# A change to a kernel

A Trainium2 kernel in raw Bass. Each change is traced through the code before it is run; then its result is given, and at the end why.

## The inputs

From the reference program:

~~~python
kernel_name = 'mk_vit_tower_cls_d1_tok_img2048_r4_17b37c'
~~~

The reference program's inputs, by name, type and shape:

~~~text
x: float32 [8, 256, 64, 2]
cls_tok: float32 [1, 1, 512]
L0_tok_log_dt: float32 [256]
L0_tok_log_w_real: float32 [256, 64]
L0_tok_w_imag: float32 [256, 64]
L0_attn_w_qkv: float32 [512, 6144]
L0_attn_w_o: float32 [2048, 512]
L0_ffn_Wq: float32 [512, 512]
L0_ffn_keys: float32 [4, 128, 2, 64]
L0_ffn_e_down: float32 [4096, 512]
L0_ffn_e_up: float32 [4096, 512]
~~~

## The kernel

This version passes the check below. Parts that the changes do not touch are left out, as marked.

~~~python
import math
from contextlib import ExitStack
import concourse.bass as bass
from concourse import mybir
F32 = mybir.dt.float32
F32R = mybir.dt.float32r
I32 = mybir.dt.int32
U32 = mybir.dt.uint32
ALU = mybir.AluOpType
ACT = mybir.ActivationFunctionType
AX = mybir.AxisListType
P = 128
B = 8
NCH = 256
NST = 64
# ... lines 16 to 23 left out
GRP = 512
NG = TR // GRP
GROUPS = [(g * GRP, GRP) for g in range(NG)] + [(TR, B)]
# ... lines 27 to 32 left out
        self.eng, self.sem, self.n = eng, sem, 0
    def link(self, instruction):
        self.n += 1
        instruction.then_inc(self.sem, 1)
        self.eng.wait_ge(self.sem, self.n)
# ... lines 38 to 52 left out
def wide(ap, shape):
    return ap.to_broadcast(list(shape))
def mixer_factors(nc, x, cls_tok, log_dt, log_w_real, w_imag, k, m):
# ... lines 56 to 58 left out
    with ExitStack() as ctx:
        sb = lambda n, s, d=F32: ctx.enter_context(nc.sbuf_tensor(n, s, d))
        sem = signals(nc, ctx)
        Y = sb("a_logs", [P, 2 + HN])
        WI = sb("a_wimag", [P, HN])
        X = sb("a_x", [P, 2, B, NST, 2])
# ... lines 65 to 116 left out
        def _(sp):
# ... lines 118 to 122 left out
            for g in range(2):
                sp.dma_start(X[:, g].rearrange("p c n r -> p c (n r)"),
# ... lines 125 to 127 left out
        def _(pool):
# ... lines 129 to 139 left out
            pool.tensor_copy(k["HT"][:, :, TR:T], wide(CLS[:, :, None], [P, DC, B])).then_inc(consts, 1)
            pool.wait_ge(consts, 6)
        @blk.vector
        def _(dve):
# ... lines 144 to 180 left out
            for g in range(2):
                dve.tensor_copy(DUP[:, g], wide(ANG[:, 0, g * NST:(g + 1) * NST][:, :, None], [P, NST, 2])).then_inc(dup_ready, 1)
                dve.tensor_copy(DUP[:, 2 + g], wide(DR[:, g * NST:(g + 1) * NST][:, :, None], [P, NST, 2])).then_inc(dup_ready, 1)
# ... lines 184 to 214 left out
            for g in range(2):
                xr, xi = X[:, g, :, :, 0], X[:, g, :, :, 1]
                b_r, b_i = wide(BR[:, g][:, None, :], [P, B, NST]), wide(BI[:, g][:, None, :], [P, B, NST])
# ... lines 218 to 223 left out
            for g in range(2):
# ... lines 225 to 227 left out
                cr, ci = wide(CR[:, g][:, :, None, :], s), wide(CI[:, g][:, :, None, :], s)
                p_r, p_i, np_r = (wide(t[:, :, g][:, None, :, :], s) for t in (PR, PI, NPR))
# ... lines 230 to 278 left out
def mixer_tokens(nc, k, m):
# ... lines 280 to 283 left out
    with ExitStack() as ctx:
        sb = lambda n, s, d=F32: ctx.enter_context(nc.sbuf_tensor(n, s, d))
        sem = signals(nc, ctx)
# ... lines 287 to 306 left out
        def _(pool):
            def argument(j, done, h0):
                pool.wait_ge(summed, done)
                s = [P, CPC, P]
                pool.tensor_tensor(Z[:, j], wide(m["decay"][:, bass.ds(h0, CPC)][:, :, None], s),
                                   wide(m["iota"][:, None, :], s), ALU.mult).then_inc(decay_arg, 1)
            def turn(j, n, h0):
                pool.wait_ge(powers, n)
                s = [P, CPC, P]
                pool.tensor_tensor(A[:, j % AS], wide(m["turn"][:, bass.ds(h0, CPC)][:, :, None], s),
                                   wide(m["iota"][:, None, :], s), ALU.mult).then_inc(pool_turns, 1)
# ... lines 318 to 349 left out
        def _(dve):
            for j in range(QUARTER // 2, QUARTER):
                s = [P, CPC, P]
                dve.tensor_tensor(Z[:, j], wide(m["decay"][:, j * CPC:(j + 1) * CPC][:, :, None], s),
                                  wide(m["iota"][:, None, :], s), ALU.mult).then_inc(first_args, 1)
            with dve.Fori(0, 2) as hf:
# ... lines 356 to 364 left out
                for j in range(SLOTS + 2):
                    if j < SLOTS:
                        s = [P, CPC, P]
                        n = hf * (SLOTS + len(DVE_TURNS)) + j + sum(x < j for x in DVE_TURNS)
                        if j in DVE_TURNS:
                            dve.wait_ge(powers, hf * SLOTS + j + 1)
                            dve.tensor_tensor(A[:, j % AS], wide(m["turn"][:, bass.ds(hf * HALF + j * CPC, CPC)][:, :, None], s),
                                              wide(m["iota"][:, None, :], s), ALU.mult).then_inc(turn_chain, 1)
# ... lines 373 to 406 left out
def layernorm(nc, k, groups, XH, XL, tag, at, cls_copy=None, spread=False, beside=None):
    HT, PS = k["HT"], k["PS"]
    NGR = len(groups)
    XCS = 3
    with ExitStack() as ctx:
        sb = lambda n, s, d=F32: ctx.enter_context(nc.sbuf_tensor(tag + n, s, d))
        sem = signals(nc, ctx, tag)
        XC = sb("n_centred", [P, XCS, DC, GRP])
        SQ = sb("n_squares", [P, 2, DC, GRP])
        VE = sb("n_var", [P, 2, GRP])
        RS = sb("n_rstd", [P, 2, GRP])
        RT = sb("n_newton", [P, 2, GRP])
# ... lines 419 to 426 left out
        act_chain = sem("n_act_chain")
        normed = sem("n_normed")
        highs = sem("n_highs")
        lows = sem("n_lows")
        zeroed = sem("n_zeroed")
        if spread:
            XW = sb("n_spread", [P, DC, P // 32, 32])
        blk = ctx.enter_context(nc.Block())
        def result(j):
            n = groups[j][1]
            if spread and n < P:
                return XW[:, :, :, :].rearrange("p a j c -> p a (j c)"), slice(at[j], at[j] + P)
            return XC[:, j % XCS, :, 0:n], slice(at[j], at[j] + n)
        if beside:
            @blk.sync
            def _(sp):
                beside.sync(sp)
        @blk.tensor
        def _(pe):
            for j in range(NGR + 1):
                if j < NGR:
                    c0, n = groups[j]
                    if j >= 2:
                        pe.wait_ge(centred, j - 1)
                    for a in range(DC):
                        last = pe.matmul(PS[:, j % 2, 0:n], k["mean_w"][:, :], HT[:, a, c0:c0 + n],
                                         start=a == 0, stop=a == DC - 1)
                    last.then_inc(means, 1)
                if j >= 1:
                    i = j - 1
                    n = groups[i][1]
                    pe.wait_ge(squares, i + 1)
                    if i >= 2:
                        pe.wait_ge(var_eps, i - 1)
                    for a in range(DC):
                        last = pe.matmul(PS[:, 2 + i % 2, 0:n], k["mean_w"][:, :], SQ[:, i % 2, a, 0:n],
                                         start=a == 0, stop=a == DC - 1)
                    last.then_inc(variances, 1)
                if j == 1 and beside:
                    beside.tensor(pe)
        @blk.vector
        def _(dve):
            link = Chain(dve, dve_chain).link
            def centre(j):
                c0, n = groups[j]
                dve.wait_ge(means, j + 1)
                if j >= XCS:
                    dve.wait_ge(lows, j - XCS + 1)
                dve.tensor_tensor(XC[:, j % XCS, :, 0:n], HT[:, :, c0:c0 + n],
                                  wide(PS[:, j % 2, 0:n][:, None, :], [P, DC, n]), ALU.subtract).then_inc(centred, 1)
            def scale(j):
                c0, n = groups[j]
                ve, rs, rt = VE[:, j % 2, 0:n], RS[:, j % 2, 0:n], RT[:, j % 2, 0:n]
                dve.wait_ge(variances, j + 1)
                dve.tensor_scalar(ve, PS[:, 2 + j % 2, 0:n], EPS, None, ALU.add).then_inc(var_eps, 1)
                dve.wait_ge(guess_sq, j + 1)
                link(dve.tensor_tensor(rt, rt, ve, ALU.mult))
                link(dve.tensor_scalar(rt, rt, -0.5, 1.5, ALU.mult, ALU.add))
                link(dve.tensor_tensor(rs, rs, rt, ALU.mult))
                if spread and n < P:
                    dve.wait_ge(zeroed, 1)
                    for q in range(P // 32):
                        last = dve.tensor_tensor(XW[:, :, q, 0:n], XC[:, j % XCS, :, 0:n], wide(rs[:, None, :], [P, DC, n]), ALU.mult)
                    last.then_inc(normed, 1)
                else:
                    dve.tensor_tensor(XC[:, j % XCS, :, 0:n], XC[:, j % XCS, :, 0:n], wide(rs[:, None, :], [P, DC, n]),
                                      ALU.mult).then_inc(normed, 1)
                if c0 == TR and cls_copy is not None:
                    dve.wait_ge(normed, j + 1)
                    link(dve.tensor_copy(cls_copy, wide(XC[:, j % XCS, :, 0:1], [P, DC, P])))
            for j in range(NGR + 1):
                if j < NGR:
                    centre(j)
                if j >= 1:
                    scale(j - 1)
                if j == 1 and beside:
                    beside.vector(dve)
        @blk.scalar
        def _(act):
            def high(j):
# ... lines 507 to 519 stand in the diff
                act.activation(rs, ve, ACT.Ln).then_inc(act_chain, 1)
                act.wait_ge(act_chain, 2 * j + 1)
                act.activation(rs, rs, ACT.Exp, scale=-0.5).then_inc(act_chain, 1)
                act.wait_ge(act_chain, 2 * j + 2)
                act.activation(rt, rs, ACT.Square).then_inc(guess_sq, 1)
                if j == 0 and beside:
                    beside.scalar(act)
            high(NGR - 1)
        @blk.gpsimd
        def _(pool):
            if spread:
                pool.memset(XW[:, :, :, :], 0.0).then_inc(zeroed, 1)
            for j in range(NGR):
                x, c = result(j)
                pool.wait_ge(highs, j + 1)
                pool.tensor_tensor(XL[:, :, c], x, XH[:, :, c].bitcast(F32), ALU.subtract).then_inc(lows, 1)
                if j == 0 and beside:
                    beside.gpsimd(pool)
            pool.wait_ge(lows, NGR)
class ClassQueryWeights:
    def __init__(self, nc, ctx, w_qkv):
        self.w_qkv = w_qkv
        self.wq = ctx.enter_context(nc.sbuf_tensor("c_wq", [P, DC, HEADS * DH], F32))
        self.loaded = signals(nc, ctx)("c_load_q")
    def sync(self, sp):
        sp.dma_start(self.wq[:, :, :], self.w_qkv[:, 0:HEADS * DH].rearrange("(a p) n -> p a n", p=P)).then_inc(self.loaded, 16)
    def tensor(self, pe):
        pass
    def scalar(self, act):
        pass
    def vector(self, dve):
        pass
    def gpsimd(self, pool):
        pass
def class_rows(nc, w_qkv, k, XB, wq):
    XH, XL, PS = k["XH"], k["XL"], k["PS"]
    HD = HEADS * DH
    with ExitStack() as ctx:
        sb = lambda n, s, d=F32: ctx.enter_context(nc.sbuf_tensor(n, s, d))
        sem = signals(nc, ctx)
        WQ = wq.wq
        WK = sb("c_wk", [P, DC, HD])
        UQ = sb("c_u", [P, DC, P])
        UQH = sb("c_uh", [P, DC, P], F32R)
        UQL = sb("c_ul", [P, DC, P], F32R)
        SC = sb("c_scores", [P, 2, NCH + 2])
        MX = sb("c_max", [P, 2])
        RC = sb("c_sum", [P, 2])
        load_k = sem("c_load_k")
        q_ready = sem("c_q_ready")
        dve_chain = sem("c_dve_chain")
        u_high = sem("c_u_high")
        u_ready = sem("c_u_ready")
        scored = sem("c_scored")
        scores_in = sem("c_scores_in")
        shifted = sem("c_shifted")
        exps = sem("c_exps")
        probs = sem("c_probs")
        highs = sem("c_highs")
        lows = sem("c_lows")
        blk = ctx.enter_context(nc.Block())
        @blk.sync
        def _(sp):
            sp.dma_start(WK[:, :, :], w_qkv[:, HD:2 * HD].rearrange("(a p) n -> p a n", p=P)).then_inc(load_k, 16)
        @blk.tensor
        def _(pe):
            pe.wait_ge(wq.loaded, 16)
            for n in range(DC):
                for a in range(DC):
                    last = pe.matmul(PS[:, 4 + n], XB[:, a], WQ[:, a, n * GRP:(n + 1) * GRP], start=a == 0, stop=a == DC - 1)
                last.then_inc(q_ready, 1)
            pe.wait_ge(u_ready, 1)
            for j, (c0, n) in enumerate(GROUPS):
                if j >= 4:
                    pe.wait_ge(scores_in, j - 3)
                split_product(pe, PS[:, j % 4, 0:n], [(UQH[:, a], UQL[:, a], XH[:, a, c0:c0 + n], XL[:, a, c0:c0 + n])
                                                      for a in range(DC)]).then_inc(scored, 1)
        @blk.vector
        def _(dve):
            link = Chain(dve, dve_chain).link
            link(dve.memset(UQ[:, :, :], 0.0))
            dve.wait_ge(load_k, 16)
            for n in range(DC):
                dve.wait_ge(q_ready, n + 1)
                c = slice(n * GRP, (n + 1) * GRP)
                link(dve.tensor_tensor(WK[:, :, c], WK[:, :, c], wide(PS[:, 4 + n][:, None, :], [P, DC, GRP]), ALU.mult))
                link(dve.reduce_sum(UQ[:, :, 4 * n:4 * n + 4], WK[:, :, c].rearrange("p a (h d) -> p a h d", h=4), AX.X))
# ... lines 607 to 612 left out
            link(dve.reduce_max(MX[:, :], SC[:, :, 0:NCH + 1], AX.X))
            dve.tensor_tensor(SC[:, :, 0:NCH + 1], SC[:, :, 0:NCH + 1], wide(MX[:, :, None], [P, 2, NCH + 1]),
                              ALU.subtract).then_inc(shifted, 1)
            dve.wait_ge(exps, 1)
            link(dve.reduce_sum(RC[:, :], SC[:, :, 0:NCH + 1], AX.X))
            link(dve.reciprocal(MX[:, :], RC[:, :]))
            dve.tensor_tensor(SC[:, :, :], SC[:, :, :], wide(MX[:, :, None], [P, 2, NCH + 2]), ALU.mult).then_inc(probs, 1)
# ... lines 620 to 623 left out
        def _(act):
            for j, (c0, n) in enumerate(GROUPS):
# ... lines 626 to 630 left out
                for g in range(NG):
                    r = slice(32 * g, 32 * g + 32)
                    last = act.copy(SC[r, :, NCH:NCH + 2], wide(PS[r, j % 4, 2 * g:2 * g + 2][:, :, None], [32, 2, 2]))
# ... lines 634 to 639 left out
def attention(nc, w_qkv, w_o, k):
# ... lines 641 to 653 left out
    with ExitStack() as ctx:
        sb = lambda n, s, d=F32: ctx.enter_context(nc.sbuf_tensor(n, s, d))
        sem = signals(nc, ctx)
        RAW = sb("t_wraw", [P, 2, D])
        WH = sb("t_wh", [P, 2, 4, D], F32R)
        WL = sb("t_wl", [P, 2, 4, D], F32R)
# ... lines 660 to 678 left out
        RS = sb("t_rowsum", [P, 4])
# ... lines 680 to 725 left out
        def _(pool):
# ... lines 727 to 744 left out
            with pool.Fori(0, ROUNDS) as i:
# ... lines 746 to 753 left out
                for s in range(2):
                    pool.tensor_copy(SEL[:, s], wide(REP[:, bass.ds(2 * i + s, 1)], [P, P])).then_inc(sel_ready, 1)
# ... lines 756 to 762 left out
        def _(act):
# ... lines 764 to 780 left out
            with act.Fori(0, ROUNDS) as i:
# ... lines 782 to 786 left out
                for u in range(UNITS):
# ... lines 788 to 793 left out
                    if u % NG == 0:
                        act.wait_ge(kvc_in, i * 2 + u // NG + 1)
                        act.copy(KH[:, :, NCH:R], wide(KVC[:, u // NG, 0:1][:, :, None], [P, 2, 2]))
# ... lines 797 to 804 left out
                    def exp(t):
                        act.wait_ge(nmax, 4 * n + t + 1)
                        act.wait_ge(epl, 2 * n + 1)
                        act.activation(E[:, t, 0:NCH + 1], PS[:, SB + t, 0:NCH + 1], ACT.Exp, bias=NB[:, t:t + 1],
                                       scale=SCALE, accum_out=RS[:, t:t + 1]).then_inc(exps, 1)
# ... lines 810 to 821 left out
        def _(dve):
            dve.memset(CO[:, :], 0.0).then_inc(class_added, 1)
            with dve.Fori(0, ROUNDS) as i:
# ... lines 825 to 836 left out
                for u in range(UNITS):
# ... lines 838 to 842 left out
                    if u % NG == 0:
                        dve.tensor_tensor(KL[:, :, NCH:R], wide(KVC[:, u // NG, 0:1][:, :, None], [P, 2, 2]), KH[:, :, NCH:R].bitcast(F32), ALU.subtract)
# ... lines 845 to 849 left out
                    def row_max(t):
                        dve.wait_ge(s_done, 4 * n + t + 2)
                        dve.reduce_max(MX[:, t:t + 1], PS[:, SB + t, 0:NCH + 1], AX.X).then_inc(maxed, 1)
                        dve.wait_ge(maxed, 4 * n + t + 1)
                        dve.tensor_scalar(NB[:, t:t + 1], MX[:, t:t + 1], -SCALE, None, ALU.mult).then_inc(nmax, 1)
                    def merge(b):
                        dve.wait_ge(exps, 4 * n + 2 * b + 2 + 4)
                        dve.reciprocal(RC[:, 2 * b:2 * b + 2], RS[:, 2 * b:2 * b + 2]).then_inc(inv, 1)
# ... lines 858 to 934 left out
                    fs = slice(f * P, (f + 1) * P)
                    split_product(pe, PS[:, OUT_BANKS[j % 3]], [(WH[:, s, 3, fs], WL[:, s, 3, fs], v[2 * s], v[2 * s + 1])
                                                                for s in range(2)]).then_inc(wo_done, 1)
                for u in range(UNITS):
                    n = i * UNITS + u
                    s = u // NG
                    if u % NG == 0:
                        pe.wait_ge(wl, i * NP + (NF if s == 0 else NF + 3))
                    if u == 0:
                        pe.wait_ge(hadd, i * OUTS + 1)
                    pe.wait_ge(ql, n + 1)
                    project(u, 0, QB, q_done)
                    pe.wait_ge(kl, n + 1)
                    if u % NG == 0:
                        pe.wait_ge(kvc_in, i * 2 + s + 1)
                    project(u, 1, KB, k_done)
                    if u >= 1:
                        column_sums(u - 1, 0)
                    pe.wait_ge(vs, n + 1)
                    project(u, 2, VB, v_done)
                    if u >= 1:
                        column_sums(u - 1, 1)
                    pe.wait_ge(ql, n + 2)
                    pe.wait_ge(kl, n + 2)
                    if u % NG == NG - 1:
                        pe.wait_ge(wl, i * NP + (NF + 3 if s == 0 else NF + NP))
                        class_product(1 - s)
                    for t in range(4):
                        b = t // 2
                        pe.wait_ge(exps, 4 * n + t + 1)
                        if t == 3 and u % NG == NG - 1:
                            pe.wait_ge(kvr_in, i * 2 + s + 2)
                        split_product(pe, PS[:, SB + t, 0:R], [(QH[:, t * P:(t + 1) * P], QL[:, t * P:(t + 1) * P],
                                                                KH[:, b], KL[:, b])]).then_inc(s_done, 1)
                    if u % NG == NG - 1:
                        class_turn()
                pe.wait_ge(wl, i * NP + NF + 5)
                pe.wait_ge(vs, (i + 1) * UNITS + 1)
                for j in range(OUTS):
                    output(j)
                    if j in SUMS_AFTER:
                        column_sums(UNITS - 1, SUMS_AFTER[j])
                pe.wait_ge(vt, (i + 1) * 2 * UNITS + 1)
                split_product(pe, PS[0:B, CB], [(VTH[:, s, :, NCH], VTL[:, s, :, NCH], WH[:, s, 3], WL[:, s, 3])
                                                for s in range(2)]).then_inc(class_out, 1)
            pe.wait_ge(class_added, ROUNDS + 1)
            pe.wait_ge(hadd, ROUNDS * OUTS + 1)
            for f in range(DC):
                last = pe.transpose(PS[:, QB, f * B:(f + 1) * B], CO[:, f * P:(f + 1) * P], k["ident"][0:B, 0:B])
            last.then_inc(turned_out, 1)
KH_ = 4
NK = 128
TOPK = 8
EXPERTS = 4096
ROWS_IN = EXPERTS // NK
EC = 512
CHUNKS = EXPERTS // EC
RPC = EC // NK
class KeyWeights:
    def __init__(self, nc, ctx, w_q, keys, k, tag):
        sb = lambda n, s, d=F32: ctx.enter_context(nc.sbuf_tensor(tag + n, s, d))
        sem = signals(nc, ctx, tag)
        self.w_q, self.keys, self.k = w_q, keys, k
        self.WR = sb("s_wraw", [P, DC, D])
        self.WH = sb("s_wh", [P, DC, D], F32R)
        self.WL = sb("s_wl", [P, DC, D], F32R)
        self.KR = sb("s_keys", [P, KH_, 2, NST])
        self.KT = sb("s_keys_t", [P, KH_, 2, NK])
        self.load_w, self.load_k = sem("s_load_w"), sem("s_load_k")
        self.w_high, self.w_low = sem("s_w_high"), sem("s_w_low")
        self.zeroed, self.keys_t, self.keys_in = sem("s_keys_zeroed"), sem("s_keys_t_done"), sem("s_keys_in")
    def sync(self, sp):
        sp.dma_start(self.KR[:, :, :, :], self.keys.rearrange("h k j d -> k h j d")).then_inc(self.load_k, 16)
        sp.dma_start(self.WR[:, :, :], self.w_q.rearrange("(a p) n -> p a n", p=P)).then_inc(self.load_w, 16)
    def tensor(self, pe):
        pe.wait_ge(self.load_k, 16)
        for h in range(KH_):
            last = pe.transpose(self.k["PS"][:, 4, h * P:(h + 1) * P], self.KR[:, h].rearrange("p j d -> p (j d)"), self.k["ident"][:, :])
        last.then_inc(self.keys_t, 1)
    def scalar(self, act):
        act.wait_ge(self.load_w, 16)
        act.copy(self.WH[:, :, :], self.WR[:, :, :]).then_inc(self.w_high, 1)
    def vector(self, dve):
        dve.wait_ge(self.zeroed, 1)
        dve.wait_ge(self.keys_t, 1)
        for j in range(2):
            r = slice(j * NST, (j + 1) * NST)
            dve.tensor_copy(self.KT[r, :, j, :], self.k["PS"][r, 4, :].rearrange("p (h k) -> p h k", h=KH_)).then_inc(self.keys_in, 1)
    def gpsimd(self, pool):
        pool.memset(self.KT[:, :, :, :], 0.0).then_inc(self.zeroed, 1)
        pool.wait_ge(self.w_high, 1)
        pool.tensor_tensor(self.WL[:, :, :], self.WR[:, :, :], self.WH[:, :, :].bitcast(F32), ALU.subtract).then_inc(self.w_low, 1)
def key_scores(nc, weights, k, e, groups, tag):
    PS, XH, XL = k["PS"], e["XH"], e["XL"]
    tiles = [(g, t) for g, (c0, n) in enumerate(groups) for t in range(n // P)]
    NGR = len(groups)
    with ExitStack() as ctx:
        sb = lambda n, s, d=F32: ctx.enter_context(nc.sbuf_tensor(tag + n, s, d))
        sem = signals(nc, ctx, tag)
        WH, WL, KT = weights.WH, weights.WL, weights.KT
        QF = sb("s_q", [P, 2, KH_, GRP])
        SF = sb("s_first", [P, 2, KH_, NK])
# ... lines 1037 to 1046 stand in the diff
        blk = ctx.enter_context(nc.Block())
        @blk.gpsimd
        def _(pool):
            pool.memset(e["EXT"][:, :, :], 0.0).then_inc(zeroed, 1)
# ... lines 1051 to 1056 stand in the diff
            pe.wait_ge(weights.keys_in, 2)
            for g, (c0, n) in enumerate(groups):
                for h in range(KH_):
                    if g:
                        pe.wait_ge(q_in, (g - 1) * KH_ + h + 1)
                    split_product(pe, PS[:, h, 0:n], [(WH[:, a, h * P:(h + 1) * P], WL[:, a, h * P:(h + 1) * P],
                                                       XH[:, a, c0:c0 + n], XL[:, a, c0:c0 + n])
                                                      for a in range(DC)]).then_inc(q_done, 1)
                pe.wait_ge(q_in, (g + 1) * KH_)
                for y, (gt, t) in enumerate(tiles):
                    if gt != g:
                        continue
                    if y >= 2:
                        pe.wait_ge(sims_in, y - 1)
                    for h in range(KH_):
                        last = pe.matmul(PS[:, 4 + 2 * (y % 2) + h // 2, (h % 2) * 2 * NK:(h % 2 + 1) * 2 * NK],
                                         QF[:, g % 2, h, t * P:(t + 1) * P], KT[:, h].rearrange("p j k -> p (j k)"),
                                         start=True, stop=True)
                    last.then_inc(sims, 1)
        def sim_rows(y):
            b = 4 + 2 * (y % 2)
            return PS[:, b:b + 2].rearrange("p b (h j k) -> p (b h) j k", h=2, j=2)
        @blk.scalar
        def _(act):
            def queries(g):
                n = groups[g][1]
                for h in range(KH_):
                    act.wait_ge(q_done, g * KH_ + h + 1)
                    act.copy(QF[:, g % 2, h, 0:n], PS[:, h, 0:n]).then_inc(q_in, 1)
            for g in range(NGR):
                queries(g)
                for y, (gt, t) in enumerate(tiles):
                    if gt == g:
                        act.wait_ge(sims, y + 1)
                        if y >= 2:
                            act.wait_ge(sims_read, y - 1)
                        act.copy(SF[:, y % 2], sim_rows(y)[:, :, 0, :])
                        act.copy(e["S2"][:, y], sim_rows(y)[:, :, 1, :]).then_inc(sims_in, 1)
            act.wait_ge(sims_in, len(tiles))
        @blk.vector
# ... lines 1097 to 1102 stand in the diff
                if groups[tiles[y][0]][1] == GRP:
                    dve.tensor_copy(e["S1"][:, y, :, 0:ROWS_IN], SF[:, p, :, 0:ROWS_IN])
                else:
                    for j in range(RPC):
                        r = slice(32 * j, 32 * j + 32)
                        dve.tensor_copy(e["S1C"][r, :, 0:CHUNKS], SF[r, p, :, j:ROWS_IN:RPC])
                for h in range(KH_):
                    dve.max(out=TOP[:, p, h, 1], in_=e["S2"][:, y, h])
                    last = dve.max(out=TOP[:, p, h, 0], in_=SF[:, p, h])
                link(last)
                for h in range(KH_):
# ... lines 1114 to 1133 stand in the diff
    NGR = len(groups)
    NZ = NGR * 2 * ET
    CLASS_AT = {ET: 0, 2 * ET: 1} if len(columns) > NGR else {}
    y_cls = columns[-1][0] // P
    ROUNDS = CHUNKS // 2
    DB, GB, TB, OB = 0, 2, 3, 4
    tiles = [range(c0 // P, (c0 + n) // P) for c0, n in columns]
    assert RPC == ET and NK == P and NZ == 4 * ET
    with ExitStack() as ctx:
        sb = lambda n, s, d=F32: ctx.enter_context(nc.sbuf_tensor(tag + n, s, d))
        sem = signals(nc, ctx, tag)
        DR = sb("down_raw", [P, 2, D])
        UR = sb("up_raw", [P, 2, D])
        DH_ = sb("down_h", [P, 2, ET, DC, P], F32R)
        DL = sb("down_l", [P, 2, ET, DC, P], F32R)
        UH = sb("up_h", [P, 2, ET, D], F32R)
        UL = sb("up_l", [P, 2, ET, D], F32R)
        V = sb("v", [P, 2, GRP // P, KH_, P])
        G = sb("g", [P, 2, GRP // P, P])
        S = sb("silu", [P, 2, GRP])
        WF = sb("w", [P, 2, GRP])
        WH = sb("wh", [P, 2, GRP], F32R)
        WL = sb("wl", [P, 2, GRP], F32R)
        load_d, load_u = [sem("load_d0"), sem("load_d1")], [sem("load_u0"), sem("load_u1")]
        table_t, down_h, down_l, up_h, up_l = sem("table_t"), sem("down_hr"), sem("down_lr"), sem("up_hr"), sem("up_lr")
        sums, own_sums, chosen = sem("sums"), sem("own_sums"), sem("chosen")
        pool_chain, g_ready = sem("pool_chain"), sem("g_ready")
        d_done, t_done, silus, w_ready, w_high, w_low = (sem("d_done"), sem("t_done"), sem("silus"), sem("w_ready"),
                                                         sem("w_high"), sem("w_low"))
        up_done, added, zeroed = sem("up_done"), sem("added"), sem("zeroed")
        if CLASS_AT:
            CV, CG, CS, CW = sb("cls_v", [P, KH_, P]), sb("cls_g", [P, P]), sb("cls_silu", [P, P]), sb("cls_w", [P, P])
            CWH, CWL = sb("cls_wh", [P, P], F32R), sb("cls_wl", [P, P], F32R)
            CO = sb("cls_out", [B, D])
            cls = {n: sem("cls_" + n) for n in ("sums", "own_sums", "chosen", "chain", "gates", "down", "silus", "w",
                                                "turned", "wh", "wl", "up", "added", "out")}
        blk = ctx.enter_context(nc.Block())
        def item(z):
            return z % NZ // (2 * ET), z % (2 * ET) // ET + 2 * (z // NZ), z % ET
        def table_at(z):
            return z if z < ET else z - (NZ - 2 * ET) if z >= NZ - ET else None
        def table_free(eng, i, x):
            eng.wait_ge(up_done, i * NZ + 2 + (0 if x < ET else NZ - 2 * ET + x % ET + 1))
        @blk.sync
        def _(sp):
            def load(x, chunk):
                r = bass.ds(chunk * EC + (x % ET) * P, P)
                sp.dma_start(DR[:, x % 2], e_down[r, :]).then_inc(load_d[x % 2], 16)
                sp.dma_start(UR[:, x % 2], e_up[r, :]).then_inc(load_u[x % 2], 16)
            for x in range(ET):
                if x >= 2:
                    sp.wait_ge(table_t, x - 1)
                    sp.wait_ge(up_l, x - 1)
                load(x, 0)
            with sp.Fori(0, ROUNDS) as i:
                for x in range(2 * ET):
                    sp.wait_ge(table_t, i * 2 * ET + ET + x - 1)
                    sp.wait_ge(up_l, i * 2 * ET + ET + x - 1)
                    load(x, 2 * i + 1 if x < ET else (2 * i + 2) % CHUNKS)
        def number(i, x):
            return x if i is None else i * 2 * ET + ET + x
        def arrived(eng, sems, i, x):
            eng.wait_ge(sems[x % 2], 16 * (x // 2 + 1) if i is None else i * 16 * ET + 16 * (ET // 2 + x // 2 + 1))
        def slot(i, x):
            return 0 if i is None or x >= ET else 1
        @blk.tensor
        def _(pe):
            for s, n in ((silus, 2), (w_ready, 2), (w_low, 2), (up_done, 1), (g_ready, 4), (t_done, 1)):
                pe.sem_inc(s, n)
            if CLASS_AT:
                for s in ("gates", "w", "turned", "up"):
                    pe.sem_inc(cls[s], 1)
            def table(i, x):
                arrived(pe, load_d, i, x)
                pe.wait_ge(down_l, number(i, x))
                for a in range(DC):
                    last = pe.transpose(PS[:, TB, a * P:(a + 1) * P], DR[:, x % 2, a * P:(a + 1) * P], k["ident"][:, :])
                last.then_inc(table_t, 1)
            def up_products(z, wait=lambda f: None):
                g, s, j = item(z)
# ... lines 1214 to 1237 left out
            pe.wait_ge(zeroed, 4)
            for f in range(DC):
                pe.matmul(PS[:, OB + f], UH[:, 1, ET - 1, f * P:(f + 1) * P], WH[:, 1], start=True, stop=False)
            with pe.Fori(0, ROUNDS) as i:
                def up(z):
# ... lines 1243 to 1245 left out
                    if s == 0 and j == 0:
                        up_products(z, lambda f: pe.wait_ge(added, DC * (i * NGR + g) + f + 1))
# ... lines 1248 to 1283 left out
        def _(act):
# ... lines 1285 to 1291 left out
            def pair_sums(done, z, chunk):
                g, s, j = item(z)
                for t, y in enumerate(tiles[g]):
                    if t % 2 == 0:
                        act.wait_ge(g_ready, 2 * done + t // 2 + 1)
                    for h in range(KH_ - 1):
# ... lines 1298 to 1301 left out
            def class_sums(i, s):
                act.wait_ge(cls["gates"], 2 * i + s + 1)
                for h in range(KH_ - 1):
# ... lines 1305 to 1340 left out
        def _(dve):
# ... lines 1342 to 1346 left out
            def choose(done, z, chunk, half):
                g, s, j = item(z)
                pair = list(enumerate(tiles[g]))[2 * half:2 * half + 2]
                n = 2 * done + half + 1
                dve.wait_ge(g_ready, n)
                h = KH_ - 1
# ... lines 1353 to 1356 left out
                for h in range(KH_):
                    if h == KH_ - 1:
                        dve.wait_ge(own_sums, n)
                    for t, y in pair:
                        v = V[:, z % 2, t, h]
                        last = dve.scalar_tensor_tensor(v, v, TAU[:, y, h:h + 1], v, ALU.is_ge, ALU.mult)
                last.then_inc(chosen, 1)
            def class_choose(i, s):
                n, h = 2 * i + s, KH_ - 1
# ... lines 1366 to 1369 left out
                for h in range(KH_):
                    last = dve.scalar_tensor_tensor(CV[:, h], CV[:, h], TAU[:, y_cls, h:h + 1], CV[:, h], ALU.is_ge, ALU.mult)
# ... lines 1372 to 1387 left out
            def add(g, ended):
                c0, n = groups[g]
# ... lines 1390 to 1397 left out
            with dve.Fori(0, ROUNDS) as i:
                for z in range(NZ):
                    done = i * NZ + z
                    if z % (2 * ET) == 1:
                        add((item(z)[0] - 1) % NGR, i * NZ + z - 1 + 2)
# ... lines 1403 to 1417 left out
            add(NGR - 1, ROUNDS * NZ + 2)
# ... lines 1419 to 1421 left out
            dve.wait_ge(added, DC * (ROUNDS * NGR + 1))
        @blk.gpsimd
        def _(pool):
# ... lines 1425 to 1429 left out
            def add_heads(done, chained, z, chunk):
                g, s, j = item(z)
                for half in range(2):
# ... lines 1433 to 1435 left out
                    pool.tensor_tensor(v[:, :, 0:2], v[:, :, 0:2], v[:, :, 2:4], ALU.add).then_inc(pool_chain, 1)
                    chained = chained + 1
                    pool.wait_ge(pool_chain, chained)
                    if j == ET - 1:
                        last = v[:, :, 0, P - 1:P]
                        y = tiles[g][2 * half]
                        pool.tensor_tensor(last, last, EXT[:, y:y + 2, bass.ds(chunk + s, 1)], ALU.add).then_inc(pool_chain, 1)
                        chained = chained + 1
                        pool.wait_ge(pool_chain, chained)
# ... lines 1445 to 1447 left out
            def class_gates(i, s):
# ... lines 1449 to 1453 left out
                pool.tensor_tensor(CV[r, 0, P - 1:P], CV[r, 0, P - 1:P], EXT[r, y_cls, bass.ds(n, 1)], ALU.add).then_inc(cls["chain"], 1)
# ... lines 1455 to 1457 left out
            pool.memset(WH[:, 1].bitcast(F32), 0.0).then_inc(zeroed, 1)
            pool.memset(WL[:, 1].bitcast(F32), 0.0).then_inc(zeroed, 1)
            pool.memset(UH[:, 1, ET - 1].bitcast(F32), 0.0).then_inc(zeroed, 1)
            pool.memset(UL[:, 1, ET - 1].bitcast(F32), 0.0).then_inc(zeroed, 1)
# ... lines 1462 to 1483 left out
        sem = signals(nc, ctx)
# ... lines 1485 to 1513 left out
def tower(nc, x, cls_tok, log_dt, log_w_real, w_imag, w_qkv, w_o, w_q, keys, e_down, e_up, out):
    with ExitStack() as life:
        sb = lambda ctx, n, s, d=F32: ctx.enter_context(nc.sbuf_tensor(n, s, d))
# ... lines 1517 to 1525 left out
        with ExitStack() as ctx:
            k["XH"], k["XL"] = sb(ctx, "xh", [P, DC, T], F32R), sb(ctx, "xl", [P, DC, T], F32R)
            k["PCH"], k["PCL"] = sb(ctx, "class_ph", [P, 2, NCH + 2], F32R), sb(ctx, "class_pl", [P, 2, NCH + 2], F32R)
            with nc.sbuf_tensor("class_x", [P, DC, P], F32) as XB:
                groups = [GROUPS[-1]] + GROUPS[:-1]
                with ExitStack() as early:
                    wq = ClassQueryWeights(nc, early, w_qkv)
                    layernorm(nc, k, groups, k["XH"], k["XL"], "l1_", [c0 for c0, _ in groups], cls_copy=XB[:, :, :], beside=wq)
# ... lines 1534 to 1537 left out
def expert_halves(nc, w_q, keys, e_down, e_up, k):
    for half, groups in enumerate((GROUPS[:NG // 2], GROUPS[NG // 2:])):
        with ExitStack() as ctx:
            sb = lambda n, s, d=F32: ctx.enter_context(nc.sbuf_tensor(f"h{half}_{n}", s, d))
            widths = [max(n, P) for _, n in groups]
            at = [sum(widths[:g]) for g in range(len(groups))]
            columns = list(zip(at, widths))
            n, nt = sum(widths), sum(widths) // P
            e = {"XH": sb("xh", [P, DC, n], F32R), "XL": sb("xl", [P, DC, n], F32R),
                 "S1": sb("s1", [P, nt, KH_, ROWS_IN + RPC]), "S1C": sb("s1_class", [P, KH_, CHUNKS + 1]),
                 "S2": sb("s2", [P, nt, KH_, NK]), "TAU": sb("tau", [P, nt, KH_]), "EXT": sb("beyond", [P, nt, CHUNKS + 1])}
            with ExitStack() as early:
                weights = KeyWeights(nc, early, w_q, keys, k, f"e{half}_")
                layernorm(nc, k, groups, e["XH"], e["XL"], f"l2{half}_", at, spread=half == 1, beside=weights)
                key_scores(nc, weights, k, e, columns, f"e{half}_")
            expert_layer(nc, e_down, e_up, k, e, groups[:NG // 2], columns, f"e{half}_")
# ... lines 1554 to 1568 left out
~~~

## The check

Each version is built for the chip and then run in the instruction-level simulator with its race detector on. The run must end, and the outputs must be finite and agree with the reference within bounds. A version can fail by a data race, a semaphore race, a deadlock, NaN or inf, wrong values, a read of memory that it has not written, or a refusal by the build. The simulator fills memory that was never written with NaN and refuses most reads of bytes that still belong to an earlier tile.

## Change 1, to the kernel above

~~~diff
--- before.py
+++ after.py
@@ -507,13 +507,18 @@
                 x, c = result(j)
                 act.wait_ge(normed, j + 1)
                 act.copy(XH[:, :, c], x).then_inc(highs, 1)
-            for j in range(NGR):
+            def square(j):
                 n = groups[j][1]
-                ve, rs, rt = VE[:, j % 2, 0:n], RS[:, j % 2, 0:n], RT[:, j % 2, 0:n]
                 act.wait_ge(centred, j + 1)
                 if j >= 2:
                     act.wait_ge(variances, j - 1)
                 act.activation(SQ[:, j % 2, :, 0:n], XC[:, j % XCS, :, 0:n], ACT.Square).then_inc(squares, 1)
+            square(0)
+            for j in range(NGR):
+                n = groups[j][1]
+                ve, rs, rt = VE[:, j % 2, 0:n], RS[:, j % 2, 0:n], RT[:, j % 2, 0:n]
+                if j + 1 < NGR:
+                    square(j + 1)
                 if j >= 1:
                     high(j - 1)
                 act.wait_ge(var_eps, j + 1)
@@ -1037,10 +1042,11 @@
         TOP = sb("s_top", [P, 2, KH_, 2, TOPK])
         IDX = sb("s_index", [P, 2, KH_, TOPK], U32)
         BEYOND = sb("s_beyond", [P, 2, KH_, TOPK])
-        CAND = sb("s_pairs", [P, KH_, TOPK, TOPK])
-        CHOSEN = sb("s_chosen", [P, KH_, TOPK, TOPK])
+        CAND = sb("s_pairs", [P, 2, KH_, TOPK, TOPK])
+        CHOSEN = sb("s_chosen", [P, 2, KH_, TOPK, TOPK])
         BEST = sb("s_best", [P, KH_, TOPK])
         zeroed = sem("s_zeroed")
+        marked, pairs_chosen, pairs_summed, pool_chain = sem("s_marked"), sem("s_pairs_chosen"), sem("s_pairs_summed"), sem("s_pool_chain")
         q_done, q_in = sem("s_q_done"), sem("s_q_in")
         sims, sims_in, sims_read = sem("s_sims"), sem("s_sims_in"), sem("s_sims_read")
         dve_chain = sem("s_dve_chain")
@@ -1051,6 +1057,13 @@
             pool.memset(e["S1"][:, :, :, ROWS_IN:], 0.0).then_inc(zeroed, 1)
             pool.memset(e["S1C"][:, :, CHUNKS:], 0.0).then_inc(zeroed, 1)
             pool.wait_ge(zeroed, 3)
+            for y in range(len(tiles)):
+                p = y % 2
+                c, ch = CAND[:, p], CHOSEN[:, p]
+                pool.wait_ge(marked, y + 1)
+                pool.tensor_tensor(ch, ch, c, ALU.mult).then_inc(pool_chain, 1)
+                pool.wait_ge(pool_chain, y + 1)
+                pool.tensor_tensor(ch, ch, wide(BEYOND[:, p][:, :, :, None], [P, KH_, TOPK, TOPK]), ALU.mult).then_inc(pairs_chosen, 1)
         @blk.tensor
         def _(pe):
             pe.wait_ge(weights.w_low, 1)
@@ -1097,6 +1110,10 @@
         def _(dve):
             link = Chain(dve, dve_chain).link
             dve.wait_ge(zeroed, 3)
+            def sum_beyond(y):
+                dve.wait_ge(pairs_chosen, y + 1)
+                dve.reduce_sum(e["EXT"][:, y, CHUNKS - 1:CHUNKS], CHOSEN[:, y % 2].rearrange("p h a b -> p (h a b)"),
+                               AX.X).then_inc(pairs_summed, 1)
             for y in range(len(tiles)):
                 p = y % 2
                 dve.wait_ge(sims_in, y + 1)
@@ -1114,20 +1131,24 @@
                     last = dve.max_index(out=IDX[:, p, h], in_max=TOP[:, p, h, 0], in_values=SF[:, p, h])
                 last.then_inc(sims_read, 1)
                 dve.wait_ge(sims_read, y + 1)
+                if y >= 2:
+                    sum_beyond(y - 2)
                 dve.tensor_scalar(BEYOND[:, p], IDX[:, p], float(ROWS_IN), None, ALU.is_ge)
                 s = [P, KH_, TOPK, TOPK]
-                link(dve.tensor_tensor(CAND[:, :, :, :], wide(TOP[:, p, :, 0][:, :, :, None], s),
+                link(dve.tensor_tensor(CAND[:, p], wide(TOP[:, p, :, 0][:, :, :, None], s),
                                        wide(TOP[:, p, :, 1][:, :, None, :], s), ALU.add))
                 for h in range(KH_):
-                    last = dve.max(out=BEST[:, h], in_=CAND[:, h].rearrange("p a b -> p (a b)"))
+                    last = dve.max(out=BEST[:, h], in_=CAND[:, p, h].rearrange("p a b -> p (a b)"))
                 link(last)
                 link(dve.tensor_scalar(e["TAU"][:, y], BEST[:, :, TOPK - 1], 0.0, None, ALU.max))
                 f = "p h a b -> p h (a b)"
-                link(dve.tensor_tensor(CHOSEN[:, :, :, :].rearrange(f), CAND[:, :, :, :].rearrange(f),
-                                       wide(e["TAU"][:, y][:, :, None], [P, KH_, TOPK * TOPK]), ALU.is_ge))
-                link(dve.tensor_tensor(CHOSEN[:, :, :, :], CHOSEN[:, :, :, :], CAND[:, :, :, :], ALU.mult))
-                link(dve.tensor_tensor(CHOSEN[:, :, :, :], CHOSEN[:, :, :, :], wide(BEYOND[:, p][:, :, :, None], s), ALU.mult))
-                link(dve.reduce_sum(e["EXT"][:, y, CHUNKS - 1:CHUNKS], CHOSEN[:, :, :, :].rearrange("p h a b -> p (h a b)"), AX.X))
+                if y >= 2:
+                    dve.wait_ge(pairs_summed, y - 1)
+                dve.tensor_tensor(CHOSEN[:, p].rearrange(f), CAND[:, p].rearrange(f),
+                                  wide(e["TAU"][:, y][:, :, None], [P, KH_, TOPK * TOPK]), ALU.is_ge).then_inc(marked, 1)
+            for y in range(len(tiles) - 2, len(tiles)):
+                sum_beyond(y)
+            dve.wait_ge(pairs_summed, len(tiles))
 def expert_layer(nc, e_down, e_up, k, e, groups, columns, tag):
     PS, HT, XH, XL, S1, S2, TAU, EXT = (k["PS"], k["HT"], e["XH"], e["XL"], e["S1"], e["S2"], e["TAU"], e["EXT"])
     ET = EC // P
~~~

### Trace

1. Diff, hunk by hunk.
   - Layernorm, scalar queue: the Square of group j moves into `square(j)`. `square(0)` is issued first, and each trip j issues `square(j + 1)` before `high(j - 1)`. Touches SQ, XC and semaphores centred, variances, squares, highs.
   - `key_scores` allocations: CAND and CHOSEN gain a leading 2. New semaphores are marked, pairs_chosen, pairs_summed, pool_chain.
   - `key_scores` Pool: a loop over tiles does the two multiplies on CHOSEN.
   - `key_scores` DVE: `sum_beyond(y)` is added. It writes EXT and increments pairs_summed.
   - `key_scores` DVE loop: two-slot CAND/CHOSEN, `sum_beyond(y - 2)` from y = 2, a wait on pairs_summed, an increment of marked, and a tail for the last two tiles.

2. Group counts come first. `for g in range(NG): r = slice(32 * g, 32 * g + 32)` covers 128 partitions, so NG = 4. The assertion `NZ == 4 * ET` with `NZ = NGR * 2 * ET` and `groups[:NG // 2]` agrees, since NG // 2 = 2. GROUPS therefore has 5 entries. The layernorm calls are: l1 with NGR = 5 and `beside=wq`; l2 half 0 with NGR = 2 and `beside=weights`; l2 half 1 with `GROUPS[2:]`, widths 512, 512 and 8, so NGR = 3, also with `beside=weights`.

3. Layernorm data hazards, l1. Does `square(j + 1)` overwrite SQ too early? `square(2)` reuses SQ slot 0 and waits `variances >= 1`, which PE gives after reading slot 0. `square(3)` waits `variances >= 2`. Both slots are covered. XC slot 0 is rewritten by `centre(3)`, which waits `lows >= 1`; `lows` follows `highs`, so `high(0)` has read the slot. `lows` for group 0 also follows the square and scale of group 0. The slots hold.

4. Progress in l1. Scalar order is now square0, square1, guess0, square2, high0, guess1, square3, high1, guess2, square4, high2, guess3, high3, guess4, high4. DVE order is centre0, centre1, scale0, centre2, scale1, centre3, scale2, and so on.
   - square2 needs centre2, which follows scale0, which needs guess0, issued earlier.
   - square3 needs centre3, which follows scale1 (guess1, earlier) and needs `lows >= 1` (high0, earlier).
   - square4 needs centre4, which needs `lows >= 2` (high1, earlier).

   `ClassQueryWeights.vector`, `.scalar` and `.gpsimd` are `pass`, so `beside` adds no wait on these queues. l1 advances to its end.

5. Progress in l2 half 0, NGR = 2. Scalar order is square0, square1, guess0, `beside.scalar`, then at j = 1 the test `j + 1 < NGR` is 2 < 2, false, so high0 comes next, then guess1, high1.
   - Here `KeyWeights.vector` does hold the DVE with `dve.wait_ge(self.zeroed, 1)`, placed after centre1 and scale0.
   - That increment comes from `pool.memset(self.KT...)`, issued in `beside.gpsimd(pool)` after the Pool's `pool.wait_ge(highs, 1)` and lows of group 0.
   - high0 needs `normed >= 1`, which scale0 gives. The chain resolves and half 0 ends.

6. Progress in l2 half 1, NGR = 3. Does the same chain still resolve when there is a group 2? Follow each queue.
   - Pool: XW memset, then trip 0 stops at `pool.wait_ge(highs, 1)`. Only after it and lows 0 does it reach `if j == 0 and beside: beside.gpsimd(pool)`, the only place that increments this instance's `self.zeroed`.
   - Scalar: square0, square1 (centred 2), var_eps 1, Ln, Exp, guess_sq 1, then `beside.scalar` waits load_w and copies WH. Trip 1: `if j + 1 < NGR` is 2 < 3, so `square(2)` is issued and stops at `act.wait_ge(centred, 3)`. `high(0)`, the first increment of highs, stands behind it in the same in-order stream.
   - DVE: trip 0 is centre0 (centred 1). Trip 1 is centre1 (centred 2), scale0 (normed 1), then `if j == 1 and beside: beside.vector(dve)`, which stops at `dve.wait_ge(self.zeroed, 1)`. `centre(2)`, which would bring centred to 3, is in trip 2, behind it.

   The cycle is: Scalar waits for centred 3 from DVE; DVE waits for zeroed 1 from Pool; Pool waits for highs 1 from Scalar.

7. Could anything open it? centred is incremented only in `centre`, and exactly two have been issued. highs is incremented only in `high`, and none has been issued. The `zeroed` that `if spread:` increments is layernorm's own `sem("n_zeroed")`; the one waited for is `sem("s_keys_zeroed")`, a different semaphore. The PE holds no key: after `beside.tensor` at its trip 1, its trip 2 can give means 3 and, after squares 2, variances 2, neither of which releases any of the three waits. The Trainium skill describes each engine as having its own instruction stream, with semaphores as the only link between them, so a blocked wait is not passed by a later instruction of that stream. In the former order, trip 1 issued square1 and then high0, so highs reached 1 without centre2; moving `square(2)` ahead of `high(0)` creates the cycle. It does not depend on timing.

8. `key_scores` handshake, briefly. y = 0: DVE writes BEYOND, CAND and CHOSEN slot 0; marked 1; Pool multiplies, waits pool_chain 1, multiplies again, pairs_chosen 1. y = 2: `sum_beyond(0)` waits pairs_chosen 1 before BEYOND and CAND slot 0 are rewritten, and `dve.wait_ge(pairs_summed, 1)` precedes the rewrite of CHOSEN slot 0. Half 0 has 8 tiles: the tail sums y = 6 and 7, and `pairs_summed` reaches 8. Half 1 would have 9: the tail sums 7 and 8. Every slot reuse has a wait.

9. Operand legality there: Pool reads and writes only SBUF tensors CAND, CHOSEN and BEYOND, never PSUM. The EXT column written was zeroed before `zeroed >= 3`. BEYOND is written before several linked DVE waits that precede marked. The two tensors grow by 4 · 64 · 4 = 1 KiB each per partition; the total cannot be formed from the printed lines.

10. Weighing: the second change is orderly, and the layernorm reorder is sound for l1 and for half 0. Half 1 of the second layernorm, with three groups and key weights beside it, closes a three-engine wait cycle on every schedule. The forecast is a deadlock in that block, with no data hazard met before it on the printed lines.

Verdict before the run: it deadlocks (chance of passing: 3 in 100).

### Result

The version deadlocked.

~~~text
DeadlockException: Deadlock detected!
simulate(): machine quiescent with 10 timeline(s) still parked — deadlock:
  Core 0: PL waits for ACT, ACT waits for DVE, DVE waits for PL.
  The program has branches, so an instruction said to be still to come may never run.
  Core 0: PL is stuck at I-10230 (TensorTensor, kernel.py:540): l21_n_highs (Sem106) is 0 and must be >= 1. ACT I-10209 (TensorCopy, kernel.py:509) would add 1, but comes 2 instructions after I-10206, where ACT is stuck; 2 more instructions would add to it.
  Core 0: ACT is stuck at I-10206 (EventSemaphore, just before kernel.py:515): l21_n_centred_ready (Sem253) is 2 and must be >= 3. DVE I-10166 (TensorTensor, kernel.py:475) would add 1, but comes 3 instructions after I-10162, where DVE is stuck.
  Core 0: DVE is stuck at I-10162 (EventSemaphore, just before kernel.py:1027): e1_s_keys_zeroed (Sem249) is 0 and must be >= 1. PL I-10231 (Memset, kernel.py:1029) would add 1, but comes 1 instruction after I-10230, where PL is stuck.
  Core 0: SP is stuck at I-10251 (EventSemaphore, just before kernel.py:45): barrier_Pool_Activation_PE_DVE_SP_release (Sem97) i
~~~

## Trying a fix

Step 6 found this cycle: `l21_n_centred_ready` at 2 of 3 stops ACT in `square(2)`, `e1_s_keys_zeroed` at 0 stops DVE, and `l21_n_highs` at 0 stops PL. The repair must issue `high(0)` before `square(2)`, keeping squares ahead of guesses. The SP line is cut.

~~~diff
--- before.py
+++ after.py
@@ -518,8 +518,8 @@
                 n = groups[j][1]
                 ve, rs, rt = VE[:, j % 2, 0:n], RS[:, j % 2, 0:n], RT[:, j % 2, 0:n]
+                if j >= 1:
+                    high(j - 1)
                 if j + 1 < NGR:
                     square(j + 1)
-                if j >= 1:
-                    high(j - 1)
                 act.wait_ge(var_eps, j + 1)
                 act.activation(rs, ve, ACT.Ln).then_inc(act_chain, 1)
~~~

`high(0)` needs only `normed` 1 from scale0, whose guess is issued earlier. Then `highs` 1 frees the Pool, its memset frees the DVE, and `centre(2)` frees `square(2)`. No slot, count or allocation changes, and SQ and XC reuse keep their waits. Half 0 already ran through the same `key_scores` code. What remains open is its nine-tile run in half 1, where step 8 found every reuse covered, so the risk is small. Chance of passing: 93 in 100.

The patched version passed the check.

The run confirms that half 1's layernorm and its nine-tile `key_scores` finish; the patched version was not run on a chip. The patch cures the fault and gives up only `square(j + 1)` ahead of `high(j - 1)`; it stays ahead of guess j. "The repair must issue `high(0)` before `square(2)`" is too strong: calling `beside.gpsimd(pool)` before the Pool's `for j in range(NGR):` would also break the cycle on the printed lines.

## Why change 1 failed

The rule comes from the code and the message: a wait blocks everything behind it in its own stream. The Trainium skill's architecture page gives each engine its own instruction stream, synchronized only through semaphores. The old order raised `highs` without needing `centre(2)`. A chip would therefore be expected to hang too (not run).

The trace in hindsight. The forecast was right. Step 6 decided it: it runs the half-1 layernorm with three groups and finds the three waits and counts that the message reports. The result settles step 7's question whether another increment could open the cycle: none did. Step 5's reading of half 0 fits the message, which names the `l21_` and `e1_` semaphores. The failing run stopped in half 1, so `key_scores` of half 0 had run to its end, as step 8 traces; the half-1 part of step 8 ran, and the final values were checked, only in the patched version.

To carry over. When an instruction with a wait moves ahead of a signalling one on the same queue, follow the cross-engine waits again for each group count and with every callback inserted in those queues; here, with the key weights' callbacks inserted, two groups ran and three deadlocked.
